# A change to a kernel

A Trainium2 kernel in Tile for eight cores. Each change is traced through the code before it is run; then its result is given, and at the end why.

## The inputs

From the reference program:

~~~python
kernel_name = 'mk_conv_preact_d2_conv_nchw512_53fb84'
~~~

The reference program's inputs, by name, type and shape, before any split over the cores:

~~~text
x: bfloat16 [8, 512, 64, 64]
L0_conv_w_q: bfloat16 [512, 512]
L0_conv_w_off1: bfloat16 [64]
L0_conv_b_off1: bfloat16 [64]
L0_conv_w_off2: bfloat16 [2, 64]
L0_conv_w_kv: bfloat16 [1024, 512]
L0_conv_w_out: bfloat16 [512, 512]
L0_conv_b_out: bfloat16 [512]
L1_conv_conv_w: bfloat16 [32, 512]
L1_conv_conv_b: bfloat16 [32]
L1_conv_dw_w: bfloat16 [32, 1, 3, 3]
L1_conv_dw_b: bfloat16 [32]
L1_conv_fc1_w: bfloat16 [256, 1024]
L1_conv_fc1_b: bfloat16 [256]
L1_conv_fc2_w: bfloat16 [1024, 256]
L1_conv_fc2_b: bfloat16 [1024]
L1_conv_de_w: bfloat16 [32, 1, 3, 3]
L1_conv_de_b: bfloat16 [32]
L1_conv_out_w: bfloat16 [512, 32]
L1_conv_out_b: bfloat16 [512]
~~~

## The kernel

This version passes the check below. Parts that the changes do not touch are left out, as marked.

~~~python
import contextlib
import numpy as np
from concourse import mybir, bass
from concourse.libnrt import (
    PhysicalAddress,
    get_dma_mask_from_physical,
    logical_to_physical_core_id,
)
BF = mybir.dt.bfloat16
F32 = mybir.dt.float32
U32 = mybir.dt.uint32
ACT = mybir.ActivationFunctionType
OP = mybir.AluOpType
AX = mybir.AxisListType
POOL = mybir.EngineType.Pool
NC_ = 8
GROUPS = [list(range(8))]
def input_shard_spec():
    return {}
def kernel(tc, ins, outs):
    nc = tc.nc
    out = outs[0]
    oc_view = out.rearrange("b c h w -> b c (h w)")
    ins = {n: h[:] for n, h in ins.items()}
    x = ins["x"]
    pid = nc.partition_id()
    tabs = [nc.dram_tensor(f"tab{m}", [8192, 64], BF) for m in range(4)]
# ... lines 28 to 33 left out
    for jt in range(2):
# ... lines 35 to 50 left out
    ):
        pa = stack.enter_context(tc.sbuf_pool(name="pa", bufs=1))
        wrk = pa
        nc.scalar.preload_act_table_set("natural_log_exp_and_others")
        def psS():
            return ps.tile([128, 1024], F32, name="S", tag="S")
        def psO():
            return ps.tile([128, 512], F32, name="O", tag="O")
        def psZ():
            return ps.tile([128, 512], F32, name="Z", tag="Z", bufs=1)
        def psW():
            return ps.tile([128, 512], F32, name="W", tag="W", bufs=1)
        ident_f = pa.tile([128, 128], F32, name="ident_f")
        nc.scalar.dma_start(out=ident_f[:], in_=ident_d[:])
        blk_f = cst.tile([128, 128], F32, name="blk_f")
        nc.scalar.dma_start(out=blk_f[:], in_=blk_d[:])
        xf = cst.tile([128, 4, 4096], BF, name="xf")
        xs = x[bass.ds(pid, 1)].rearrange("b (k p) h w -> p (b k) (h w)", p=128)
        wq_n = pa.tile([128, 4, 512], BF, name="wq_n")
        for k in range(4):
            for h in range(2):
                nc.sync.dma_start(out=xf[:, k, h * 2048 : h * 2048 + 2048], in_=xs[:, k, h * 2048 : h * 2048 + 2048])
            if k == 1:
                nc.sync.dma_start(out=wq_n[:], in_=ins["L0_conv_w_q"].rearrange("(t p) c -> p t c", p=128))
        woff1 = pa.tile([128, 1], F32, name="woff1")
        boff1 = pa.tile([128, 1], F32, name="boff1")
        w2b = pa.tile([128, 4], F32, name="w2b")
# ... lines 78 to 87 left out
        base_t = pa.tile([128, 32], F32, name="base_t")
        nc.sync.dma_start(out=base_t[:], in_=base_d[:])
        goff_t = pa.tile([128, 16], F32, name="goff_t")
        nc.sync.dma_start(out=goff_t[:], in_=goff_d[:])
        wkv_n = pa.tile([128, 8, 512], BF, name="wkv_n")
        nc.sync.dma_start(out=wkv_n[:], in_=ins["L0_conv_w_kv"].rearrange("(t p) c -> p t c", p=128))
        wo_n = pa.tile([128, 4, 512], BF, name="wo_n")
        nc.sync.dma_start(out=wo_n[:], in_=ins["L0_conv_w_out"].rearrange("(t p) c -> p t c", p=128))
        convw_n = pa.tile([32, 512], BF, name="convw_n")
        nc.sync.dma_start(out=convw_n[:], in_=ins["L1_conv_conv_w"])
        outw_n = pa.tile([128, 4, 32], BF, name="outw_n")
# ... lines 99 to 101 left out
        f1_n = pa.tile([128, 2, 160], BF, name="f1_n")
# ... lines 103 to 105 left out
        f2a_n = pa.tile([128, 256], BF, name="f2a_n")
        f2b_n = pa.tile([32, 256], BF, name="f2b_n")
        nc.sync.dma_start(out=f2a_n[:], in_=ins["L1_conv_fc2_w"][bass.ds(n0, 128), :])
        nc.sync.dma_start(out=f2b_n[:], in_=ins["L1_conv_fc2_w"][bass.ds(n1, 32), :])
        mask = cst.tile([128, 1], F32, name="mask")
        nc.sync.dma_start(out=mask[:], in_=msk_d[bass.ds(pid, 1), :].rearrange("o p -> p o"))
        f2brow = cst.tile([128, 160], BF, name="f2brow")
# ... lines 113 to 115 left out
        dwb = cst.tile([32, 1], F32, name="dwb")
        nc.gpsimd.dma_start(out=dwb[:], in_=ins["L1_conv_dw_b"].unsqueeze(1))
        dww = pa.tile([128, 9], BF, name="dww")
# ... lines 119 to 122 left out
        dew = pa.tile([128, 9], BF, name="dew")
        outb = cst.tile([128, 4], F32, name="outb")
        bout = cst.tile([128, 4], F32, name="bout")
        f1b = cst.tile([128, 2], F32, name="f1b")
        convb = cst.tile([32, 1], F32, name="convb")
        deb = cst.tile([32, 1], BF, name="deb")
# ... lines 129 to 137 left out
        ident = cst.tile([128, 128], BF, name="ident")
        nc.vector.tensor_copy(ident[:], ident_f[:])
        blk2_f = cst.tile([128, 128], F32, name="blk2_f")
        nc.vector.tensor_scalar(blk2_f[:], blk_f[:], 1.0 / 4096.0, None, op0=OP.mult)
        ones = cst.tile([128, 64], BF, name="ones")
        nc.gpsimd.memset(ones[:], 1.0)
        wqT = pa.tile([128, 4, 512], BF, name="wqT")
        wkvT = pa.tile([128, 4, 1024], BF, name="wkvT")
        woT = cst.tile([128, 4, 512], BF, name="woT")
        flip = [0]
        def evac(dst, src):
            flip[0] ^= 1
            if flip[0]:
                nc.vector.tensor_copy(dst, src)
            else:
                nc.scalar.copy(dst, src)
        def transpose_weight(dst, src, nt):
            for t0 in range(0, nt, 4):
                for k in range(4):
                    pt = ps.tile([128, 1024], BF, name="TO", tag="O")
                    for t in range(4):
                        nc.tensor.transpose(
                            pt[:, t * 128 : t * 128 + 128], src[:, t0 + t, k * 128 : k * 128 + 128], ident[:]
                        )
                    evac(dst[:, k, t0 * 128 : t0 * 128 + 512], pt[:, 0:512])
        transpose_weight(wqT, wq_n, 4)
        NB = 5
        st_b = pa.tile([128, 4, NB, 6], F32, name="st_b")
        mv = cst.tile([128, 4, 2], F32, name="mv")
        sa = cst.tile([128, 4], F32, name="sa")
        sq = cst.tile([128, 4], F32, name="sq")
        ND = NB * 512
        for k in range(4):
            for s in range(NB):
                nc.vector.bn_stats(st_b[:, k, s, :], xf[:, k, s * 512 : s * 512 + 512])
            junk = pa.tile([128, 4096 - ND], BF, name="junk", bufs=1)
            nc.scalar.activation(junk[:], xf[:, k, ND:], ACT.Copy, accum_out=sa[:, k : k + 1])
            junk2 = pa.tile([128, 4096 - ND], BF, name="junk2", tag="junk", bufs=1)
            nc.scalar.activation(junk2[:], xf[:, k, ND:], ACT.Square, accum_out=sq[:, k : k + 1])
            nc.vector.bn_aggr(mv[:, k, :], st_b[:, k].rearrange("p s d -> p (s d)"))
        me = cst.tile([128, 2, 4], F32, name="me")
        tmp4 = cst.tile([128, 4], F32, name="tmp4")
# ... lines 180 to 186 left out
        def group_norm(me_ap, ab, eps, wrk):
            pg = psW()
            nc.tensor.matmul(pg[:, 0:8], lhsT=blk_f[:], rhs=me_ap, start=True, stop=True)
            gs = wrk.tile([128, 2, 4], F32, name="gs")
            nc.vector.tensor_copy(gs[:].rearrange("p a b -> p (a b)"), pg[:, 0:8])
            t1 = wrk.tile([128, 4], F32, name="t1")
            nc.vector.tensor_tensor(t1[:], gs[:, 0, :], gs[:, 0, :], op=OP.mult)
            nc.vector.scalar_tensor_tensor(t1[:], gs[:, 1, :], eps, t1[:], op0=OP.add, op1=OP.subtract)
            nc.scalar.activation(t1[:], t1[:], ACT.Ln)
            nc.scalar.activation(ab[:, 0, :], t1[:], ACT.Exp, scale=-0.5)
            nc.vector.scalar_tensor_tensor(ab[:, 1, :], gs[:, 0, :], -1.0, ab[:, 0, :], op0=OP.mult, op1=OP.mult)
            return pg
        ab1 = cst.tile([128, 2, 4], F32, name="ab1")
        group_norm(me[:].rearrange("p a b -> p (a b)"), ab1, 1e-5, pa)
        for k in range(4):
            if k == 1:
                nc.scalar.activation(
                    xf[:, k, :], xf[:, k, :], ACT.Identity, bias=ab1[:, 1, k : k + 1], scale=ab1[:, 0, k : k + 1]
                )
            else:
                nc.vector.tensor_scalar(
                    xf[:, k, :], xf[:, k, :], ab1[:, 0, k : k + 1], ab1[:, 1, k : k + 1], op0=OP.mult, op1=OP.add
                )
        transpose_weight(wkvT, wkv_n, 8)
        transpose_weight(woT, wo_n, 4)
        cwT = cst.tile([128, 4, 32], BF, name="cwT")
        pt = ps.tile([128, 512], BF, name="T", tag="W", bufs=1)
        for k in range(4):
            nc.tensor.transpose(pt[:, k * 32 : k * 32 + 32], convw_n[:, k * 128 : k * 128 + 128], ident[0:32, 0:32])
        nc.vector.tensor_copy(cwT[:].rearrange("p a b -> p (a b)"), pt[:, 0:128])
        ow_rep = pa.tile([128, 4, 4, 32], BF, name="ow_rep")
        nc.vector.tensor_copy(ow_rep[:], outw_n[:].unsqueeze(2).broadcast_to([128, 4, 4, 32]))
        pt = ps.tile([128, 512], BF, name="T", tag="W", bufs=1)
        for t in range(4):
            nc.tensor.transpose(pt[:, t * 128 : t * 128 + 128], ow_rep[:, t].rearrange("p s c -> p (s c)"), ident[:])
        ow4 = pa.tile([128, 512], BF, name="ow4")
        nc.vector.tensor_copy(ow4[:], pt[:])
        pb = psW()
        for t in range(4):
            nc.tensor.matmul(
                pb[:, t : t + 1], lhsT=ow4[0:32, t * 128 : t * 128 + 128], rhs=deb[:], start=True, stop=True
            )
        cb = cst.tile([128, 4], F32, name="cb")
        nc.vector.tensor_tensor(cb[:], pb[:, 0:4], outb[:], op=OP.add)
        tap = pa.tile([128, 4], F32, name="tap")
# ... lines 232 to 244 left out
        owp = cst.tile([128, 4, 512], BF, name="owp")
        for ph in range(4):
            nc.vector.tensor_scalar(owp[:, ph, :], ow4[:], tap[:, ph : ph + 1], None, op0=OP.mult)
        f1a = cst.tile([128, 256], BF, name="f1a")
        f1e = cst.tile([32, 256], BF, name="f1e")
        pt = ps.tile([128, 512], BF, name="T", tag="W", bufs=1)
        for t in range(2):
            nc.tensor.transpose(pt[:, t * 128 : t * 128 + 128], f1_n[:, t, 0:128], ident[:])
            nc.tensor.transpose(pt[0:32, 256 + t * 128 : 256 + t * 128 + 128], f1_n[:, t, 128:160], ident[:])
        nc.vector.tensor_copy(f1a[:], pt[:, 0:256])
        nc.vector.tensor_scalar(f1e[:], pt[0:32, 256:512], mask[0:32, :], None, op0=OP.mult)
        f2T = cst.tile([128, 2, 160], BF, name="f2T")
        pt = ps.tile([128, 512], BF, name="T", tag="W", bufs=1)
        for t in range(2):
            nc.tensor.transpose(pt[:, t * 160 : t * 160 + 128], f2a_n[:, t * 128 : t * 128 + 128], ident[:])
            nc.tensor.transpose(
                pt[:, t * 160 + 128 : t * 160 + 160], f2b_n[:, t * 128 : t * 128 + 128], ident[0:32, 0:32]
            )
        ptv = pt[:, 0:320].rearrange("p (t n) -> p t n", t=2)
        nc.vector.tensor_copy(f2T[:, :, 0:128], ptv[:, :, 0:128])
        nc.vector.tensor_scalar(f2T[:, :, 128:160], ptv[:, :, 128:160], mask[:], None, op0=OP.mult)
        nc.vector.tensor_scalar(f2brow[:, 128:160], f2brow[:, 128:160], mask[:], None, op0=OP.mult)
        diag = cst.tile([128, 9, 32], BF, name="diag")
# ... lines 268 to 274 left out
        cws = [cst.tile([128, 4, 64], BF, name=f"cws{i}") for i in range(2)]
        for i in range(2):
            nc.gpsimd.memset(cws[i][:], 0.0)
        ybz = cst.tile([128, 1], F32, name="ybz")
        nc.gpsimd.memset(ybz[:], 0.0)
        ypad = [cst.tile([128, 10, 66], BF, name=f"ypad{i}") for i in range(2)]
        ystk = [cst.tile([128, 4, 32], BF, name=f"ystk{i}") for i in range(2)]
# ... lines 282 to 284 left out
        kvT = pa.tile([128, 2, 512], BF, name="kvT")
        kvf = pa.tile([128, 4, 256], BF, name="kvf")
        qcs = [cst.tile([128, 8, 512], BF, name=f"qc{m}") for m in range(4)]
        qts, gats = {}, {}
        def q_table(m, tbs):
            if 0 in tbs:
                qts[m] = pa.tile([128, 32, 128], BF, name="qt", bufs=4)
            qt = qts[m]
            tv = tabs[m][:].rearrange("(p t g) c -> p (t g c)", p=128, g=2)
            for tb in tbs:
                pS = psS()
                for t in range(8):
                    tt = tb * 8 + t
                    for k in range(4):
                        nc.tensor.matmul(
                            pS[:, t * 128 : t * 128 + 128],
                            lhsT=xf[:, k, tt::32],
                            rhs=wqT[:, k, m * 128 : m * 128 + 128],
                            start=(k == 0),
                            stop=(k == 3),
                        )
                nc.scalar.copy(qt[:, tb * 8 : tb * 8 + 8, :].rearrange("p t c -> p (t c)"), pS[:])
                if tb % 2:
                    lo = (tb - 1) * 1024
                    nc.sync.dma_start(
                        out=tv[:, lo : lo + 2048], in_=qt[:].rearrange("p t c -> p (t c)")[:, lo : lo + 2048]
                    )
        def q_gather(m):
            gat = pa.tile([128, 2, 2, 2, 3, 64], BF, name="gat", bufs=2)
            for jt in range(2):
                for g in range(2):
                    for r in range(2):
                        q = ((jt * 4 + m) * 2 + g) * 2 + r
                        nc.gpsimd.indirect_dma_start(
                            gat[:, jt, g, r].rearrange("p a c -> p (a c)"),
                            None,
                            tabs[m][:],
                            bass.IndirectOffsetOnAxis(ap=idx[:, q : q + 1], axis=0),
                        )
            gats[m] = gat
        def q_sum(m):
            gat = gats[m]
            for jt in range(2):
                q0 = (jt * 4 + m) * 2
                wv = wc[:, q0 : q0 + 2].rearrange("p g r c -> p (g r) c").unsqueeze(3).broadcast_to([128, 4, 2, 64])
                pr = pa.tile([128, 2, 4, 64], BF, name="pr", bufs=2)
                nc.vector.tensor_tensor(
                    pr[:].rearrange("p g (r a) c -> p (g r) a c", a=2),
                    gat[:, jt, :, :, 0:3:2, :].rearrange("p g r a c -> p (g r) a c"),
                    wv,
                    op=OP.mult,
                )
                h2 = pa.tile([128, 2, 2, 64], BF, name="h2", bufs=2)
                nc.vector.tensor_tensor(h2[:], pr[:, :, 0:2, :], pr[:, :, 2:4, :], op=OP.add)
                nc.vector.tensor_tensor(
                    kvT[:, jt, m * 128 : m * 128 + 128].rearrange("p (g c) -> p g c", g=2),
                    h2[:, :, 0, :],
                    h2[:, :, 1, :],
                    op=OP.add,
                )
        def q_feats(m):
            pt = ps.tile([128, 512], BF, name="T", tag="W", bufs=1)
            for jt in range(2):
                nc.tensor.transpose(
                    pt[:, jt * 128 : jt * 128 + 128], kvT[:, jt, m * 128 : m * 128 + 128], ident[:]
                )
            nc.vector.tensor_copy(kvf[:, m, :], pt[:, 0:256])
        def q_exchange(m, cc):
            qs = pa.tile([128, 8, 512], BF, name="qs", bufs=2)
            qv = qs[:].rearrange("c r (p t) -> c t (r p)", t=32)
            for tb in range(4):
                pt = ps.tile([128, 1024], BF, name="TO", tag="O")
                for t in range(8):
                    nc.tensor.transpose(pt[:, t * 128 : t * 128 + 128], qts[m][:, tb * 8 + t, :], ident[:])
                cp = nc.vector.tensor_copy if tb % 2 else nc.scalar.copy
                cp(qv[:, tb * 8 : tb * 8 + 8, :], pt[:].rearrange("c (t p) -> c t p", t=8))
            cc.remote_dma_broadcast_einops(qcs[m][:], qs[:], remote_sem=cc.sems[m], rearrange="R P S F -> S P R F")
            cc.wait_inc(cc.sems[m], 16, acquire=[qcs[m][:]])
        kv_mine = cst.tile([128, 4, 512], BF, name="kv_mine")
        pkv = {}
        def kv_part(m):
            if m == 0:
                pkv["k"], pkv["v"] = psS(), psS()
            pk, pv = pkv["k"], pkv["v"]
            for jt in range(2):
                nc.tensor.matmul(
                    pv[:, jt * 512 : jt * 512 + 512],
                    lhsT=kvf[:, m, jt * 128 : jt * 128 + 128],
                    rhs=wkvT[:, m, 512:1024],
                    start=(m == 0),
                    stop=(m == 3),
                )
            if m == 3:
                for ot in range(4):
                    for k in range(4):
                        nc.tensor.matmul(
                            pk[:, ot * 256 : ot * 256 + 256],
                            lhsT=wkvT[:, k, ot * 128 : ot * 128 + 128],
                            rhs=kvf[:, k, :],
                            start=(k == 0),
                            stop=(k == 3),
                        )
        def kv_store():
            pk, pv = pkv["k"], pkv["v"]
            nc.vector.tensor_scalar(
                kv_mine[:, :, 0:256], pk[:].rearrange("p (m j) -> p m j", m=4), 0.125, None, op0=OP.mult
            )
            nc.scalar.copy(
                kv_mine[:, :, 256:512].rearrange("p m (t c) -> p t m c", t=2),
                pv[:].rearrange("p (t m c) -> p t m c", t=2, m=4),
            )
        with tc.collective(replica_groups=GROUPS, shared_outs=[t[:] for t in qcs], sems=4) as cc:
            with tc.manual_schedule():
                xds = xf[:].rearrange("p k (h w) -> p k h w", w=64)
                tg = pa.tile([128, 4, 256], F32, name="tg")
                for m2 in range(2):
                    pq = psO()
                    for mm in range(2):
                        m = m2 * 2 + mm
                        for k in range(4):
                            nc.tensor.matmul(
                                pq[:, mm * 256 : mm * 256 + 256],
                                lhsT=wqT[:, k, m * 128 : m * 128 + 128],
                                rhs=xds[:, k, ::4, ::4],
                                start=(k == 0),
                                stop=(k == 3),
                            )
                    nc.scalar.activation(
                        tg[:, 2 * m2 : 2 * m2 + 2, :].rearrange("p a b -> p (a b)"), pq[:], ACT.Gelu, bias=boff1[:], scale=woff1[:]
                    )
                q_table(0, [0])
                po = psW()
                for jt in range(2):
                    for m in range(4):
                        c0 = (jt * 4 + m) * 4
                        nc.tensor.matmul(
                            po[:, c0 : c0 + 4], lhsT=tg[:, m, jt * 128 : jt * 128 + 128], rhs=w2b[:], start=True, stop=True
                        )
                off = pa.tile([128, 32], F32, name="off")
                th = nc.scalar.activation(off[:], po[:, 0:32], ACT.Tanh)
                pl = nc.scalar.preload_act_table_set("natural_log_exp_and_others")
                tc.add_manual_dep(
                    pl.ins,
                    th.ins.name,
                    mybir.DependencyInfo(mybir.DependencyClass.Sync, mybir.DependencyReason.DATA),
                    reason="table set for the attention phase",
                )
                pp = pa.tile([128, 32], F32, name="pp")
                nc.vector.scalar_tensor_tensor(pp[:], off[:], 4.0 * 64.0 / 15.0, base_t[:], op0=OP.mult, op1=OP.add)
                fl = pa.tile([128, 32], F32, name="fl")
                nc.vector.tensor_scalar(fl[:], pp[:], -0.5, 0.0, op0=OP.add, op1=OP.max)
                nc.vector.tensor_scalar(fl[:], fl[:], 62.0, 8388608.0, op0=OP.min, op1=OP.add)
                nc.vector.tensor_scalar(fl[:], fl[:], -8388608.0, None, op0=OP.add)
                flv = fl[:].rearrange("p (q d) -> p q d", d=2)
                idf = pa.tile([128, 16, 2], F32, name="idf")
                nc.vector.scalar_tensor_tensor(idf[:, :, 0], flv[:, :, 0], 64.0, flv[:, :, 1], op0=OP.mult, op1=OP.add)
                nc.vector.scalar_tensor_tensor(idf[:, :, 0], idf[:, :, 0], 2.0, goff_t[:], op0=OP.mult, op1=OP.add)
                nc.vector.tensor_scalar(idf[:, :, 1], idf[:, :, 0], 128.0, None, op0=OP.add)
                idx = pa.tile([128, 32], U32, name="idx")
                nc.vector.tensor_copy(idx[:], idf[:].rearrange("p a b -> p (a b)"))
                wt = pa.tile([128, 2, 32], F32, name="wt")
                nc.vector.tensor_tensor(wt[:, 0, :], fl[:], pp[:], op=OP.subtract)
                nc.vector.tensor_scalar(wt[:, 1, :], wt[:, 0, :], 1.0, None, op0=OP.add)
                wneg = pa.tile([128, 2, 32], F32, name="wneg")
                nc.vector.tensor_scalar(wneg[:], wt[:], -1.0, None, op0=OP.mult)
                nc.vector.tensor_tensor(wt[:], wt[:], wneg[:], op=OP.max)
                nc.vector.tensor_scalar(wt[:], wt[:], -1.0, 1.0, op0=OP.mult, op1=OP.add)
                nc.vector.tensor_scalar(wt[:], wt[:], 0.0, None, op0=OP.max)
                wtv = wt[:].rearrange("p n (q d) -> p n q d", d=2)
                wc = pa.tile([128, 16, 2, 2], BF, name="wc")
                for r in range(2):
                    for c in range(2):
                        nc.vector.tensor_tensor(wc[:, :, r, c], wtv[:, r, :, 0], wtv[:, c, :, 1], op=OP.mult)
                q_table(0, [1, 2, 3])
                q_gather(0)
                q_table(1, [0, 1, 2, 3])
                q_gather(1)
                q_table(2, [0, 1, 2, 3])
                q_gather(2)
                q_table(3, [0, 1])
                q_sum(0)
                q_feats(0)
                q_table(3, [2, 3])
                q_gather(3)
                q_exchange(0, cc)
                q_sum(1)
                q_feats(1)
                q_exchange(1, cc)
                q_exchange(2, cc)
                q_sum(2)
                q_feats(2)
                kv_part(0)
                kv_part(1)
                q_exchange(3, cc)
                kv_part(2)
                q_sum(3)
                q_feats(3)
                kv_part(3)
                kv_store()
        xkv = xf[:].rearrange("p m (b n) -> p m b n", n=512)
        with tc.collective(replica_groups=GROUPS, shared_outs=[xf[:]], sems=4) as cc:
            for m in range(4):
                cc.remote_dma_broadcast_einops(
                    xkv[:, m], kv_mine[:, m, :], remote_sem=cc.sems[m], repeat="R p f -> S p R f"
                )
                cc.wait_inc(cc.sems[m], 16, acquire=[xkv[:, m]])
        stack.close()
        wrk = stack.enter_context(tc.sbuf_pool(name="pb", bufs=2, reuse_waits="tile"))
        x2s, sts, y1s, atts, Ps, SS, heads = {}, {}, {}, {}, {}, {}, {}
        NST = 7
        stg = [wrk.tile([128, 7, 512], BF, name=f"stg{i}", bufs=1) for i in range(NST)]
        yas = [wrk.tile([128, 8, 64], F32, name=f"ya{i}", bufs=1) for i in range(2)]
        salls = [wrk.tile([128, 8, 8], F32, name=f"sall{i}", bufs=1) for i in range(8)]
        def S(b, m):
            P = wrk.tile([128, 2, 2, 512], BF, name="P", tag="P", bufs=3)
# ... lines 500 to 511 left out
        def Z(b, m):
            P = Ps[b, m]
# ... lines 514 to 523 left out
            lz = wrk.tile([128, 512], F32, name="lz", bufs=1)
            nc.scalar.activation(lz[:], pZ[:], ACT.Ln)
            rz = wrk.tile([128, 512], F32, name="rz")
            nc.scalar.activation(rz[:], lz[:], ACT.Exp, scale=-1.0)
            Ps[b, m] = (P, rz)
        def O(b, m):
            P, rz = Ps.pop((b, m))
            if m == 0:
                atts[b] = wrk.tile([128, 4, 512], BF, name="att", bufs=1)
# ... lines 533 to 544 left out
        def X(b):
            xc = wrk.tile([128, 4, 512], BF, name="xc", bufs=5)
            nc.sync.dma_start(
                out=xc[:], in_=x[b].rearrange("(k p) h w -> p k (h w)", p=128)[:, :, bass.ds(pid * 512, 512)]
            )
            x2s[b] = xc
        def W(b, ots):
            x2 = x2s[b]
            att = atts[b]
            if 0 in ots:
                sts[b] = wrk.tile([128, 2, 4], F32, name="st")
# ... lines 556 to 575 left out
        def Wsq(b):
            st, x2 = sts[b], x2s[b]
            for ot in range(4):
                jk = wrk.tile([128, 512], BF, name="jk")
# ... lines 580 to 591 left out
        def Wsend(b):
            st = sts[b]
            sa_ = salls[b]
            cc.remote_dma_broadcast_einops(
                sa_[:], st[:].rearrange("p a b -> p (a b)"), remote_sem=cc.sems[b], repeat="R p f -> S p R f"
            )
            done = 4 * (b - 2) + 1
            if done > 0:
                for d in copied[done - 1]:
                    after(cc.last_trigger, d, "slots free")
            cc.wait_inc(cc.sems[b], 16, acquire=[sa_[:]])
            sts[b] = sa_
        def H1a(b):
            me2 = wrk.tile([128, 8], F32, name="me2")
            nc.vector.tensor_reduce(out=me2[:], in_=sts[b][:].rearrange("p r f -> p f r"), op=OP.add, axis=AX.X)
            heads[b] = me2
        def H1b(b):
            me2 = heads[b]
            pg = psW()
            nc.tensor.matmul(pg[:, 0:8], lhsT=blk2_f[:], rhs=me2[:], start=True, stop=True)
            gs = wrk.tile([128, 2, 4], F32, name="gs")
            nc.vector.tensor_copy(gs[:].rearrange("p a b -> p (a b)"), pg[:, 0:8])
            t1 = wrk.tile([128, 4], F32, name="t1")
            nc.vector.tensor_tensor(t1[:], gs[:, 0, :], gs[:, 0, :], op=OP.mult)
            nc.vector.scalar_tensor_tensor(t1[:], gs[:, 1, :], 1e-5, t1[:], op0=OP.add, op1=OP.subtract)
            heads[b] = pg, gs, t1
        def H1c(b):
            pg, gs, t1 = heads[b]
            ab = wrk.tile([128, 2, 4], F32, name="ab2")
            nc.scalar.activation(t1[:], t1[:], ACT.Ln)
            nc.scalar.activation(ab[:, 0, :], t1[:], ACT.Exp, scale=-0.5)
            nm = wrk.tile([128, 4], BF, name="nm")
            nc.vector.scalar_tensor_tensor(nm[:], gs[:, 0, :], -1.0, ab[:, 0, :], op0=OP.mult, op1=OP.mult)
            cw = cws[b % 2]
            nc.vector.tensor_tensor(cw[:, :, 0:32], cwT[:], ab[:, 0, :].unsqueeze(2).broadcast_to([128, 4, 32]), op=OP.mult)
            heads[b] = cw, nm, pg
# ... lines 628 to 643 left out
        def H3(b):
# ... lines 645 to 657 left out
            ydc = wrk.tile([32, 160], BF, name="ydc")
# ... lines 659 to 661 left out
        def H4(b):
            ydc = heads[b]
            pt = ps.tile([128, 512], BF, name="T", tag="W", bufs=1)
            nc.tensor.transpose(pt[:, 0:32], ydc[:, 0:128], ident[0:32, 0:32])
            nc.tensor.transpose(pt[0:32, 32:64], ydc[:, 128:160], ident[0:32, 0:32])
            yd = wrk.tile([128, 2, 32], BF, name="yd")
            nc.vector.tensor_copy(yd[:, 0, :], pt[:, 0:32])
            nc.vector.tensor_copy(yd[0:32, 1, :], pt[0:32, 32:64])
            heads[b] = yd
        def H5(b):
# ... lines 672 to 688 left out
            y1 = wrk.tile([128, 64], F32, name="y1")
# ... lines 690 to 697 left out
        def T2a(b):
            ysum = wrk.tile([128, 64], F32, name="ysum")
            nc.vector.tensor_reduce(out=ysum[:], in_=y1s[b][:].rearrange("p r f -> p f r"), op=OP.add, axis=AX.X)
            yr = wrk.tile([128, 2, 4, 32], BF, name="yr")
# ... lines 702 to 731 left out
        def after(later, earlier, why):
            tc.add_manual_dep(
                later.ins,
                earlier.ins.name,
                mybir.DependencyInfo(mybir.DependencyClass.Sync, mybir.DependencyReason.DATA),
                reason=why,
            )
        copied = []
        def T3(b, ot):
            yk = ystk[b % 2]
            fo = wrk.tile([128, 512], BF, name="fo", bufs=4)
# ... lines 743 to 785 left out
        def run(f, b, *a):
            if 0 <= b < 8:
                f(b, *a)
        bufs = [t[:] for t in salls + yas + stg]
# ... lines 790 to 832 left out
~~~

## The check

Each version is built for the chip and then run in the instruction-level simulator with its race detector on. The run must end, and the outputs must be finite and agree with the reference within bounds. A version can fail by a data race, a semaphore race, a deadlock, NaN or inf, wrong values, a read of memory that it has not written, or a refusal by the build. The simulator fills memory that was never written with NaN and refuses most reads of bytes that still belong to an earlier tile. Tile gives a tile its slot at its first write; tiles of one tag take their slots in the order in which the code first writes them, while other ready work may be reordered; a deadlock over slots is found when the kernel is built. The race detector takes semaphore waits and drains, with what follows from them, as order. Queue order serves between TensorE's matmuls and transposes, except in the row-tile case below; on another engine it does not order a compute instruction's write after an earlier compute instruction's read, whatever the distance. It also counts as data races, when nothing orders them, two engines on one PSUM bank and 32-partition quadrant, reads included; two matmuls from different row tiles of one tiling mode into one bank and quadrant; and two Pool instructions in which different Q7 cores both read or both write the same 16 partitions, the cores being counted from each operand's start partition. A wait on an engine's compute instruction covers its earlier compute instructions. Most reads of SBUF or PSUM bytes last written under another tensor's name are refused, padding included.

## Change 1, to the kernel above

~~~diff
--- before.py
+++ after.py
@@ -70,8 +70,7 @@
         for k in range(4):
             for h in range(2):
                 nc.sync.dma_start(out=xf[:, k, h * 2048 : h * 2048 + 2048], in_=xs[:, k, h * 2048 : h * 2048 + 2048])
-            if k == 1:
-                nc.sync.dma_start(out=wq_n[:], in_=ins["L0_conv_w_q"].rearrange("(t p) c -> p t c", p=128))
+        nc.sync.dma_start(out=wq_n[:], in_=ins["L0_conv_w_q"].rearrange("(t p) c -> p t c", p=128))
         woff1 = pa.tile([128, 1], F32, name="woff1")
         boff1 = pa.tile([128, 1], F32, name="boff1")
         w2b = pa.tile([128, 4], F32, name="w2b")
@@ -151,16 +150,15 @@
                 nc.vector.tensor_copy(dst, src)
             else:
                 nc.scalar.copy(dst, src)
-        def transpose_weight(dst, src, nt):
-            for t0 in range(0, nt, 4):
-                for k in range(4):
-                    pt = ps.tile([128, 1024], BF, name="TO", tag="O")
-                    for t in range(4):
-                        nc.tensor.transpose(
-                            pt[:, t * 128 : t * 128 + 128], src[:, t0 + t, k * 128 : k * 128 + 128], ident[:]
-                        )
-                    evac(dst[:, k, t0 * 128 : t0 * 128 + 512], pt[:, 0:512])
-        transpose_weight(wqT, wq_n, 4)
+        def transpose_weight(dst, src, t0):
+            for k in range(4):
+                pt = ps.tile([128, 1024], BF, name="TO", tag="O")
+                for t in range(4):
+                    nc.tensor.transpose(
+                        pt[:, t * 128 : t * 128 + 128], src[:, t0 + t, k * 128 : k * 128 + 128], ident[:]
+                    )
+                evac(dst[:, k, t0 * 128 : t0 * 128 + 512], pt[:, 0:512])
+        transpose_weight(wqT, wq_n, 0)
         NB = 5
         st_b = pa.tile([128, 4, NB, 6], F32, name="st_b")
         mv = cst.tile([128, 4, 2], F32, name="mv")
@@ -198,36 +196,12 @@
             return pg
         ab1 = cst.tile([128, 2, 4], F32, name="ab1")
         group_norm(me[:].rearrange("p a b -> p (a b)"), ab1, 1e-5, pa)
-        for k in range(4):
-            if k == 1:
-                nc.scalar.activation(
-                    xf[:, k, :], xf[:, k, :], ACT.Identity, bias=ab1[:, 1, k : k + 1], scale=ab1[:, 0, k : k + 1]
-                )
-            else:
-                nc.vector.tensor_scalar(
-                    xf[:, k, :], xf[:, k, :], ab1[:, 0, k : k + 1], ab1[:, 1, k : k + 1], op0=OP.mult, op1=OP.add
-                )
-        transpose_weight(wkvT, wkv_n, 8)
-        transpose_weight(woT, wo_n, 4)
         cwT = cst.tile([128, 4, 32], BF, name="cwT")
-        pt = ps.tile([128, 512], BF, name="T", tag="W", bufs=1)
-        for k in range(4):
-            nc.tensor.transpose(pt[:, k * 32 : k * 32 + 32], convw_n[:, k * 128 : k * 128 + 128], ident[0:32, 0:32])
-        nc.vector.tensor_copy(cwT[:].rearrange("p a b -> p (a b)"), pt[:, 0:128])
-        ow_rep = pa.tile([128, 4, 4, 32], BF, name="ow_rep")
-        nc.vector.tensor_copy(ow_rep[:], outw_n[:].unsqueeze(2).broadcast_to([128, 4, 4, 32]))
-        pt = ps.tile([128, 512], BF, name="T", tag="W", bufs=1)
-        for t in range(4):
-            nc.tensor.transpose(pt[:, t * 128 : t * 128 + 128], ow_rep[:, t].rearrange("p s c -> p (s c)"), ident[:])
-        ow4 = pa.tile([128, 512], BF, name="ow4")
-        nc.vector.tensor_copy(ow4[:], pt[:])
-        pb = psW()
-        for t in range(4):
-            nc.tensor.matmul(
-                pb[:, t : t + 1], lhsT=ow4[0:32, t * 128 : t * 128 + 128], rhs=deb[:], start=True, stop=True
-            )
         cb = cst.tile([128, 4], F32, name="cb")
-        nc.vector.tensor_tensor(cb[:], pb[:, 0:4], outb[:], op=OP.add)
+        owp = cst.tile([128, 4, 512], BF, name="owp")
+        f1a = cst.tile([128, 256], BF, name="f1a")
+        f1e = cst.tile([32, 256], BF, name="f1e")
+        f2T = cst.tile([128, 2, 160], BF, name="f2T")
         tap = pa.tile([128, 4], F32, name="tap")
         nc.gpsimd.memset(tap[:], 0.0)
         ktab = {(0, 0): 1, (1, 0): 2, (1, 1): 0}
@@ -242,28 +216,6 @@
                                 tap[32 * s : 32 * s + 32, py * 2 + px : py * 2 + px + 1],
                                 dew[32 * s : 32 * s + 32, ti : ti + 1],
                             )
-        owp = cst.tile([128, 4, 512], BF, name="owp")
-        for ph in range(4):
-            nc.vector.tensor_scalar(owp[:, ph, :], ow4[:], tap[:, ph : ph + 1], None, op0=OP.mult)
-        f1a = cst.tile([128, 256], BF, name="f1a")
-        f1e = cst.tile([32, 256], BF, name="f1e")
-        pt = ps.tile([128, 512], BF, name="T", tag="W", bufs=1)
-        for t in range(2):
-            nc.tensor.transpose(pt[:, t * 128 : t * 128 + 128], f1_n[:, t, 0:128], ident[:])
-            nc.tensor.transpose(pt[0:32, 256 + t * 128 : 256 + t * 128 + 128], f1_n[:, t, 128:160], ident[:])
-        nc.vector.tensor_copy(f1a[:], pt[:, 0:256])
-        nc.vector.tensor_scalar(f1e[:], pt[0:32, 256:512], mask[0:32, :], None, op0=OP.mult)
-        f2T = cst.tile([128, 2, 160], BF, name="f2T")
-        pt = ps.tile([128, 512], BF, name="T", tag="W", bufs=1)
-        for t in range(2):
-            nc.tensor.transpose(pt[:, t * 160 : t * 160 + 128], f2a_n[:, t * 128 : t * 128 + 128], ident[:])
-            nc.tensor.transpose(
-                pt[:, t * 160 + 128 : t * 160 + 160], f2b_n[:, t * 128 : t * 128 + 128], ident[0:32, 0:32]
-            )
-        ptv = pt[:, 0:320].rearrange("p (t n) -> p t n", t=2)
-        nc.vector.tensor_copy(f2T[:, :, 0:128], ptv[:, :, 0:128])
-        nc.vector.tensor_scalar(f2T[:, :, 128:160], ptv[:, :, 128:160], mask[:], None, op0=OP.mult)
-        nc.vector.tensor_scalar(f2brow[:, 128:160], f2brow[:, 128:160], mask[:], None, op0=OP.mult)
         diag = cst.tile([128, 9, 32], BF, name="diag")
         nc.gpsimd.memset(diag[:], 0.0)
         for s in range(2):
@@ -282,6 +234,42 @@
         for i in range(2):
             nc.gpsimd.memset(ypad[i][:], 0.0)
             nc.gpsimd.memset(ystk[i][:], 0.0)
+        def prep_rest():
+            pt = ps.tile([128, 512], BF, name="T", tag="W", bufs=1)
+            for k in range(4):
+                nc.tensor.transpose(pt[:, k * 32 : k * 32 + 32], convw_n[:, k * 128 : k * 128 + 128], ident[0:32, 0:32])
+            nc.vector.tensor_copy(cwT[:].rearrange("p a b -> p (a b)"), pt[:, 0:128])
+            ow_rep = pa.tile([128, 4, 4, 32], BF, name="ow_rep")
+            nc.vector.tensor_copy(ow_rep[:], outw_n[:].unsqueeze(2).broadcast_to([128, 4, 4, 32]))
+            pt = ps.tile([128, 512], BF, name="T", tag="W", bufs=1)
+            for t in range(4):
+                nc.tensor.transpose(pt[:, t * 128 : t * 128 + 128], ow_rep[:, t].rearrange("p s c -> p (s c)"), ident[:])
+            ow4 = pa.tile([128, 512], BF, name="ow4")
+            nc.vector.tensor_copy(ow4[:], pt[:])
+            pb = psW()
+            for t in range(4):
+                nc.tensor.matmul(
+                    pb[:, t : t + 1], lhsT=ow4[0:32, t * 128 : t * 128 + 128], rhs=deb[:], start=True, stop=True
+                )
+            nc.vector.tensor_tensor(cb[:], pb[:, 0:4], outb[:], op=OP.add)
+            for ph in range(4):
+                nc.vector.tensor_scalar(owp[:, ph, :], ow4[:], tap[:, ph : ph + 1], None, op0=OP.mult)
+            pt = ps.tile([128, 512], BF, name="T", tag="W", bufs=1)
+            for t in range(2):
+                nc.tensor.transpose(pt[:, t * 128 : t * 128 + 128], f1_n[:, t, 0:128], ident[:])
+                nc.tensor.transpose(pt[0:32, 256 + t * 128 : 256 + t * 128 + 128], f1_n[:, t, 128:160], ident[:])
+            nc.vector.tensor_copy(f1a[:], pt[:, 0:256])
+            nc.vector.tensor_scalar(f1e[:], pt[0:32, 256:512], mask[0:32, :], None, op0=OP.mult)
+            pt = ps.tile([128, 512], BF, name="T", tag="W", bufs=1)
+            for t in range(2):
+                nc.tensor.transpose(pt[:, t * 160 : t * 160 + 128], f2a_n[:, t * 128 : t * 128 + 128], ident[:])
+                nc.tensor.transpose(
+                    pt[:, t * 160 + 128 : t * 160 + 160], f2b_n[:, t * 128 : t * 128 + 128], ident[0:32, 0:32]
+                )
+            ptv = pt[:, 0:320].rearrange("p (t n) -> p t n", t=2)
+            nc.vector.tensor_copy(f2T[:, :, 0:128], ptv[:, :, 0:128])
+            nc.vector.tensor_scalar(f2T[:, :, 128:160], ptv[:, :, 128:160], mask[:], None, op0=OP.mult)
+            nc.vector.tensor_scalar(f2brow[:, 128:160], f2brow[:, 128:160], mask[:], None, op0=OP.mult)
         kvT = pa.tile([128, 2, 512], BF, name="kvT")
         kvf = pa.tile([128, 4, 256], BF, name="kvf")
         qcs = [cst.tile([128, 8, 512], BF, name=f"qc{m}") for m in range(4)]
@@ -310,7 +298,7 @@
                         out=tv[:, lo : lo + 2048], in_=qt[:].rearrange("p t c -> p (t c)")[:, lo : lo + 2048]
                     )
         def q_gather(m):
-            gat = pa.tile([128, 2, 2, 2, 3, 64], BF, name="gat", bufs=2)
+            gat = pa.tile([128, 2, 2, 2, 3, 64], BF, name="gat", bufs=4)
             for jt in range(2):
                 for g in range(2):
                     for r in range(2):
@@ -359,13 +347,16 @@
                 cp = nc.vector.tensor_copy if tb % 2 else nc.scalar.copy
                 cp(qv[:, tb * 8 : tb * 8 + 8, :], pt[:].rearrange("c (t p) -> c t p", t=8))
             cc.remote_dma_broadcast_einops(qcs[m][:], qs[:], remote_sem=cc.sems[m], rearrange="R P S F -> S P R F")
-            cc.wait_inc(cc.sems[m], 16, acquire=[qcs[m][:]])
         kv_mine = cst.tile([128, 4, 512], BF, name="kv_mine")
+        kpart = pa.tile([128, 1024], F32, name="kpart")
         pkv = {}
         def kv_part(m):
             if m == 0:
-                pkv["k"], pkv["v"] = psS(), psS()
-            pk, pv = pkv["k"], pkv["v"]
+                pkv["v"] = psS()
+            pv = pkv["v"]
+            if m == 2 or m == 3:
+                pk = psS()
+                ks = (0, 1, 2) if m == 2 else (3,)
             for jt in range(2):
                 nc.tensor.matmul(
                     pv[:, jt * 512 : jt * 512 + 512],
@@ -375,119 +366,156 @@
                     stop=(m == 3),
                 )
             if m == 3:
-                for ot in range(4):
+                nc.scalar.copy(
+                    kv_mine[:, :, 256:512].rearrange("p m (t c) -> p t m c", t=2),
+                    pv[:].rearrange("p (t m c) -> p t m c", t=2, m=4),
+                )
+            if m < 2:
+                return
+            for ot in range(4):
+                for k in ks:
+                    nc.tensor.matmul(
+                        pk[:, ot * 256 : ot * 256 + 256],
+                        lhsT=wkvT[:, k, ot * 128 : ot * 128 + 128],
+                        rhs=kvf[:, k, :],
+                        start=(k == ks[0]),
+                        stop=(k == ks[-1]),
+                    )
+            if m == 2:
+                nc.vector.tensor_scalar(kpart[:], pk[:], 0.125, None, op0=OP.mult)
+            else:
+                nc.vector.scalar_tensor_tensor(
+                    kv_mine[:, :, 0:256],
+                    pk[:].rearrange("p (m j) -> p m j", m=4),
+                    0.125,
+                    kpart[:].rearrange("p (m j) -> p m j", m=4),
+                    op0=OP.mult,
+                    op1=OP.add,
+                )
+        xkv = xf[:].rearrange("p m (b n) -> p m b n", n=512)
+        xds = xf[:].rearrange("p k (h w) -> p k h w", w=64)
+        xd = pa.tile([128, 4, 256], BF, name="xd")
+        tg = pa.tile([128, 4, 256], F32, name="tg")
+        with (
+            tc.collective(replica_groups=GROUPS, shared_outs=[t[:] for t in qcs] + [xf[:]], sems=8) as cc,
+            tc.manual_schedule(),
+        ):
+            for k in range(4):
+                xdk = xd[:, k, :].rearrange("p (h w) -> p h w", w=16)
+                if k % 2:
+                    nc.scalar.activation(
+                        xdk, xds[:, k, ::4, ::4], ACT.Identity, bias=ab1[:, 1, k : k + 1], scale=ab1[:, 0, k : k + 1]
+                    )
+                else:
+                    nc.vector.tensor_scalar(
+                        xdk, xds[:, k, ::4, ::4], ab1[:, 0, k : k + 1], ab1[:, 1, k : k + 1], op0=OP.mult, op1=OP.add
+                    )
+            for k in range(4):
+                if k == 1:
+                    nc.scalar.activation(
+                        xf[:, k, :], xf[:, k, :], ACT.Identity, bias=ab1[:, 1, k : k + 1], scale=ab1[:, 0, k : k + 1]
+                    )
+                else:
+                    nc.vector.tensor_scalar(
+                        xf[:, k, :], xf[:, k, :], ab1[:, 0, k : k + 1], ab1[:, 1, k : k + 1], op0=OP.mult, op1=OP.add
+                    )
+            for m2 in range(2):
+                pq = psO()
+                for mm in range(2):
+                    m = m2 * 2 + mm
                     for k in range(4):
                         nc.tensor.matmul(
-                            pk[:, ot * 256 : ot * 256 + 256],
-                            lhsT=wkvT[:, k, ot * 128 : ot * 128 + 128],
-                            rhs=kvf[:, k, :],
+                            pq[:, mm * 256 : mm * 256 + 256],
+                            lhsT=wqT[:, k, m * 128 : m * 128 + 128],
+                            rhs=xd[:, k, :],
                             start=(k == 0),
                             stop=(k == 3),
                         )
-        def kv_store():
-            pk, pv = pkv["k"], pkv["v"]
-            nc.vector.tensor_scalar(
-                kv_mine[:, :, 0:256], pk[:].rearrange("p (m j) -> p m j", m=4), 0.125, None, op0=OP.mult
+                nc.scalar.activation(
+                    tg[:, 2 * m2 : 2 * m2 + 2, :].rearrange("p a b -> p (a b)"),
+                    pq[:],
+                    ACT.Gelu,
+                    bias=boff1[:],
+                    scale=woff1[:],
+                )
+            po = psW()
+            for jt in range(2):
+                for m in range(4):
+                    c0 = (jt * 4 + m) * 4
+                    nc.tensor.matmul(
+                        po[:, c0 : c0 + 4], lhsT=tg[:, m, jt * 128 : jt * 128 + 128], rhs=w2b[:], start=True, stop=True
+                    )
+            off = pa.tile([128, 32], F32, name="off")
+            th = nc.scalar.activation(off[:], po[:, 0:32], ACT.Tanh)
+            pl = nc.scalar.preload_act_table_set("natural_log_exp_and_others")
+            tc.add_manual_dep(
+                pl.ins,
+                th.ins.name,
+                mybir.DependencyInfo(mybir.DependencyClass.Sync, mybir.DependencyReason.DATA),
+                reason="table set for the attention phase",
             )
-            nc.scalar.copy(
-                kv_mine[:, :, 256:512].rearrange("p m (t c) -> p t m c", t=2),
-                pv[:].rearrange("p (t m c) -> p t m c", t=2, m=4),
-            )
-        with tc.collective(replica_groups=GROUPS, shared_outs=[t[:] for t in qcs], sems=4) as cc:
-            with tc.manual_schedule():
-                xds = xf[:].rearrange("p k (h w) -> p k h w", w=64)
-                tg = pa.tile([128, 4, 256], F32, name="tg")
-                for m2 in range(2):
-                    pq = psO()
-                    for mm in range(2):
-                        m = m2 * 2 + mm
-                        for k in range(4):
-                            nc.tensor.matmul(
-                                pq[:, mm * 256 : mm * 256 + 256],
-                                lhsT=wqT[:, k, m * 128 : m * 128 + 128],
-                                rhs=xds[:, k, ::4, ::4],
-                                start=(k == 0),
-                                stop=(k == 3),
-                            )
-                    nc.scalar.activation(
-                        tg[:, 2 * m2 : 2 * m2 + 2, :].rearrange("p a b -> p (a b)"), pq[:], ACT.Gelu, bias=boff1[:], scale=woff1[:]
-                    )
-                q_table(0, [0])
-                po = psW()
-                for jt in range(2):
-                    for m in range(4):
-                        c0 = (jt * 4 + m) * 4
-                        nc.tensor.matmul(
-                            po[:, c0 : c0 + 4], lhsT=tg[:, m, jt * 128 : jt * 128 + 128], rhs=w2b[:], start=True, stop=True
-                        )
-                off = pa.tile([128, 32], F32, name="off")
-                th = nc.scalar.activation(off[:], po[:, 0:32], ACT.Tanh)
-                pl = nc.scalar.preload_act_table_set("natural_log_exp_and_others")
-                tc.add_manual_dep(
-                    pl.ins,
-                    th.ins.name,
-                    mybir.DependencyInfo(mybir.DependencyClass.Sync, mybir.DependencyReason.DATA),
-                    reason="table set for the attention phase",
-                )
-                pp = pa.tile([128, 32], F32, name="pp")
-                nc.vector.scalar_tensor_tensor(pp[:], off[:], 4.0 * 64.0 / 15.0, base_t[:], op0=OP.mult, op1=OP.add)
-                fl = pa.tile([128, 32], F32, name="fl")
-                nc.vector.tensor_scalar(fl[:], pp[:], -0.5, 0.0, op0=OP.add, op1=OP.max)
-                nc.vector.tensor_scalar(fl[:], fl[:], 62.0, 8388608.0, op0=OP.min, op1=OP.add)
-                nc.vector.tensor_scalar(fl[:], fl[:], -8388608.0, None, op0=OP.add)
-                flv = fl[:].rearrange("p (q d) -> p q d", d=2)
-                idf = pa.tile([128, 16, 2], F32, name="idf")
-                nc.vector.scalar_tensor_tensor(idf[:, :, 0], flv[:, :, 0], 64.0, flv[:, :, 1], op0=OP.mult, op1=OP.add)
-                nc.vector.scalar_tensor_tensor(idf[:, :, 0], idf[:, :, 0], 2.0, goff_t[:], op0=OP.mult, op1=OP.add)
-                nc.vector.tensor_scalar(idf[:, :, 1], idf[:, :, 0], 128.0, None, op0=OP.add)
-                idx = pa.tile([128, 32], U32, name="idx")
-                nc.vector.tensor_copy(idx[:], idf[:].rearrange("p a b -> p (a b)"))
-                wt = pa.tile([128, 2, 32], F32, name="wt")
-                nc.vector.tensor_tensor(wt[:, 0, :], fl[:], pp[:], op=OP.subtract)
-                nc.vector.tensor_scalar(wt[:, 1, :], wt[:, 0, :], 1.0, None, op0=OP.add)
-                wneg = pa.tile([128, 2, 32], F32, name="wneg")
-                nc.vector.tensor_scalar(wneg[:], wt[:], -1.0, None, op0=OP.mult)
-                nc.vector.tensor_tensor(wt[:], wt[:], wneg[:], op=OP.max)
-                nc.vector.tensor_scalar(wt[:], wt[:], -1.0, 1.0, op0=OP.mult, op1=OP.add)
-                nc.vector.tensor_scalar(wt[:], wt[:], 0.0, None, op0=OP.max)
-                wtv = wt[:].rearrange("p n (q d) -> p n q d", d=2)
-                wc = pa.tile([128, 16, 2, 2], BF, name="wc")
-                for r in range(2):
-                    for c in range(2):
-                        nc.vector.tensor_tensor(wc[:, :, r, c], wtv[:, r, :, 0], wtv[:, c, :, 1], op=OP.mult)
-                q_table(0, [1, 2, 3])
-                q_gather(0)
-                q_table(1, [0, 1, 2, 3])
-                q_gather(1)
-                q_table(2, [0, 1, 2, 3])
-                q_gather(2)
-                q_table(3, [0, 1])
-                q_sum(0)
-                q_feats(0)
-                q_table(3, [2, 3])
-                q_gather(3)
-                q_exchange(0, cc)
-                q_sum(1)
-                q_feats(1)
-                q_exchange(1, cc)
-                q_exchange(2, cc)
-                q_sum(2)
-                q_feats(2)
-                kv_part(0)
-                kv_part(1)
-                q_exchange(3, cc)
-                kv_part(2)
-                q_sum(3)
-                q_feats(3)
-                kv_part(3)
-                kv_store()
-        xkv = xf[:].rearrange("p m (b n) -> p m b n", n=512)
-        with tc.collective(replica_groups=GROUPS, shared_outs=[xf[:]], sems=4) as cc:
+            pp = pa.tile([128, 32], F32, name="pp")
+            nc.vector.scalar_tensor_tensor(pp[:], off[:], 4.0 * 64.0 / 15.0, base_t[:], op0=OP.mult, op1=OP.add)
+            fl = pa.tile([128, 32], F32, name="fl")
+            nc.vector.tensor_scalar(fl[:], pp[:], -0.5, 0.0, op0=OP.add, op1=OP.max)
+            nc.vector.tensor_scalar(fl[:], fl[:], 62.0, 8388608.0, op0=OP.min, op1=OP.add)
+            nc.vector.tensor_scalar(fl[:], fl[:], -8388608.0, None, op0=OP.add)
+            flv = fl[:].rearrange("p (q d) -> p q d", d=2)
+            idf = pa.tile([128, 16, 2], F32, name="idf")
+            nc.vector.scalar_tensor_tensor(idf[:, :, 0], flv[:, :, 0], 64.0, flv[:, :, 1], op0=OP.mult, op1=OP.add)
+            nc.vector.scalar_tensor_tensor(idf[:, :, 0], idf[:, :, 0], 2.0, goff_t[:], op0=OP.mult, op1=OP.add)
+            nc.vector.tensor_scalar(idf[:, :, 1], idf[:, :, 0], 128.0, None, op0=OP.add)
+            idx = pa.tile([128, 32], U32, name="idx")
+            nc.vector.tensor_copy(idx[:], idf[:].rearrange("p a b -> p (a b)"))
+            q_table(0, [0, 1, 2, 3])
+            q_gather(0)
+            wt = pa.tile([128, 2, 32], F32, name="wt")
+            nc.vector.tensor_tensor(wt[:, 0, :], fl[:], pp[:], op=OP.subtract)
+            nc.vector.tensor_scalar(wt[:, 1, :], wt[:, 0, :], 1.0, None, op0=OP.add)
+            wneg = pa.tile([128, 2, 32], F32, name="wneg")
+            nc.vector.tensor_scalar(wneg[:], wt[:], -1.0, None, op0=OP.mult)
+            nc.vector.tensor_tensor(wt[:], wt[:], wneg[:], op=OP.max)
+            nc.vector.tensor_scalar(wt[:], wt[:], -1.0, 1.0, op0=OP.mult, op1=OP.add)
+            nc.vector.tensor_scalar(wt[:], wt[:], 0.0, None, op0=OP.max)
+            wtv = wt[:].rearrange("p n (q d) -> p n q d", d=2)
+            wc = pa.tile([128, 16, 2, 2], BF, name="wc")
+            for r in range(2):
+                for c in range(2):
+                    nc.vector.tensor_tensor(wc[:, :, r, c], wtv[:, r, :, 0], wtv[:, c, :, 1], op=OP.mult)
+            q_table(1, [0, 1, 2, 3])
+            q_gather(1)
+            q_table(2, [0, 1, 2, 3])
+            q_gather(2)
+            q_sum(0)
+            q_table(3, [0, 1, 2, 3])
+            q_gather(3)
+            q_sum(1)
+            q_feats(0)
+            q_exchange(0, cc)
+            q_feats(1)
+            transpose_weight(wkvT, wkv_n, 0)
+            q_exchange(1, cc)
+            transpose_weight(wkvT, wkv_n, 4)
+            q_sum(2)
+            q_exchange(2, cc)
+            q_feats(2)
+            kv_part(0)
+            kv_part(1)
+            kv_part(2)
+            q_exchange(3, cc)
+            q_sum(3)
+            q_feats(3)
+            kv_part(3)
+            for m in range(4):
+                cc.wait_inc(cc.sems[m], 16, acquire=[qcs[m][:]])
             for m in range(4):
                 cc.remote_dma_broadcast_einops(
-                    xkv[:, m], kv_mine[:, m, :], remote_sem=cc.sems[m], repeat="R p f -> S p R f"
-                )
-                cc.wait_inc(cc.sems[m], 16, acquire=[xkv[:, m]])
+                    xkv[:, m], kv_mine[:, m, :], remote_sem=cc.sems[4 + m], repeat="R p f -> S p R f"
+                )
+            for m in range(4):
+                cc.wait_inc(cc.sems[4 + m], 16, acquire=[xkv[:, m]])
+            transpose_weight(woT, wo_n, 0)
+            prep_rest()
         stack.close()
         wrk = stack.enter_context(tc.sbuf_pool(name="pb", bufs=2, reuse_waits="tile"))
         x2s, sts, y1s, atts, Ps, SS, heads = {}, {}, {}, {}, {}, {}, {}
~~~

### Trace

1. The hunks, in order.
 - The `wq_n` load moves behind all eight `xf` loads.
 - `transpose_weight` takes a start tile `t0` and does one group of four (tag O).
 - The in-place normalisation of `xf`, the `wkvT` and `woT` transposes, and the `cwT`, `ow4`, `cb`, `owp`, `f1a`, `f1e`, `f2T` work leave their place. The `cst` tiles are still created there. `prep_rest` holds the small work (tag W).
 - `gat` goes from `bufs=2` to `bufs=4`.
 - `wait_inc` leaves `q_exchange`.
 - `kv_part` splits the K product at m=2 and m=3, with a new tile `kpart`; `kv_store` is gone (tag S).
 - New `xd`. One collective with `qcs` and `xf` as shared outputs and 8 semaphores replaces two with 4 each. Everything up to `prep_rest()` sits in the manual schedule.

2. `wq_n`: one write under one name, still issued before `transpose_weight(wqT, wq_n, 0)`. With `t0=0` the destination is columns 0 to 511, all of `wqT`. Closed.

3. `wkvT`: calls with 0 and 4 fill columns 0..511 and 512..1023, reading `wkv_n` tiles 0..3 and 4..7. First reader: `kv_part(0)`, `rhs=wkvT[:, m, 512:1024]`, printed after both calls. `kv_part(2)` reads `ot*128`, at most column 511. `woT` is filled before `stack.close()`. Closed by call order.

4. `xd`: each k takes the stride-4 samples of raw `xf`, 16x16 = 256 values, with the same scale and bias. Could the in-place pass run first and normalise twice? All four `xd` writes are printed before it. For k=3 ScalarE reads `xf[:, 3]` for `xd` and VectorE then overwrites it; both name the tile, so a dependency is drawn. For k=0 both are on VectorE, and the same tracking covers write after read. The matmul gets `rhs=xd[:, k, :]`, 256 bf16, contiguous. Closed.

5. Do names exist when called? `q_gather(0)` needs `idx`, built just before; `q_sum(0)` needs `wc`, built before `q_table(1, ...)`. `q_feats(0)` follows `q_sum(0)`, and each m has the order gather, sum, feats. `q_exchange(m)` needs only `qts[m]`; four buffers hold four tables. `kv_part(0..2)` come after `q_feats(2)`, and `kv_part(3)` after `q_feats(3)`. Closed.

6. PSUM tag S: 2 banks per tile. Tags Z and W have one one-bank buffer each; the pool line that gives S and O their count is left out. Two S slots must exist, since the old code held `pkv["k"], pkv["v"]` together. New sequence: `pv` is written first at m=0 (slot A), `pk` at m=2 (slot B, freed by the `kpart` write), `pk` at m=3. Can that third tile wait on a `pv` that is never freed? `pv` gets its last matmuls, then `nc.scalar.copy(kv_mine[:, :, 256:512]...)`, and only then is `pk` first written, although `psS()` is called earlier. Slot A or B is reachable. No cycle.

7. Accumulation: `pv[:, jt*512...]` is one bank per jt, with start at m=0 and stop at m=3; nothing else starts in those banks. In `pk`, ot=0 and ot=1 share a bank (256 fp32 each). Group ot=0 runs k=0,1,2 to its stop before ot=1 starts; the start clears bits, not data, as the Trainium skill's PSUM page says. At m=3 `ks=(3,)` gives start and stop both true. Sum: 0.125*(k0+k1+k2) + 0.125*k3, the first part kept in fp32. Right value.

8. The VectorE `scalar_tensor_tensor` has `pk` in PSUM and `kpart` in SBUF, so one PSUM tensor, and output in SBUF. The page's limit of one tensor input from PSUM is met. `kpart` is fully written (1024 columns) at m=2. `kv_mine` columns 0..255 come from VectorE and 256..511 from ScalarE, all before the sends. Closed.

9. `qs` has `bufs=2`: exchange 2 reuses exchange 0's slot, and the receive wait no longer stands between. Is the source still being read? That wait concerned `qcs`; the slot release follows the send's own access of `qs[:]`, a tracked tile. The printed lines show no use of the receive wait for this. Closed by that tracking.

10. Semaphores: `sems[0..3]` serve the `qcs` sends and `sems[4..7]` the `xf` sends, `cc.sems[4 + m]` on both sides. Each gets one round and one wait for 16. No wait can be met by another round. The total is 8, as before.

11. The main question: may a peer write `xf` while this core still reads it? Formerly the second collective's entry covered `xf` after the last read. Now entry comes before the normalisation and the tables. Follow the chain: the last `xf` reads are the matmuls of `q_table(3, [0, 1, 2, 3])`. They feed `qts[3]`, whose tiles are transposed into `qs`, whose send raises `sems[3]` on every core. A peer sends `xkv` only after the loop `cc.wait_inc(cc.sems[m], 16, acquire=[qcs[m][:]])` for m=0..3. Sixteen means all eight senders arrived, this core among them.

12. Are earlier reads covered? Tables 0..2 precede on TensorE, whose matmuls complete in program order, and the `xd` reads and in-place writes precede those by dependency. The chain reaches every local access.

13. Is the send ordered behind the wait on the sender? No tile dependency links `qcs` to `kv_mine`; there is the written order in the manual schedule. That holds if wait and trigger share a queue, which is not printed. `Wsend` shows `cc.wait_inc` following `cc.last_trigger`, with `after(cc.last_trigger, d, "slots free")` announcing freed slots through a received semaphore; this scheme makes sense only where later triggers sit behind waits. Residual risk.

14. Could the ready signal for `xf` deadlock? At entry it depends on this core's earlier accesses (loads, statistics), which need no peer. The waits come after all sends of their round on each core, so no cycle between cores.

15. Space: `gat` adds 2 x 3072, `kpart` 4096, `xd` 2048, so 12288 B. Big `pa` tiles: qt 32768, qs 16384, gat 12288, weights and their transposes 31616, tg and kpart 8192, xd 2048, kvT and kvf 4096, junk 3072, pr, h2, ow_rep and ow4 5120, with small ones about 118000. `cst`: xf and qcs 65536, the rest about 22000. Total near 205500 B of about 208 KiB; over 5 KiB spare.

16. `prep_rest`: tag W with one buffer; each tile is copied out before the next is written, and `pb` is read into `cb`. `tap` is finished before the block, and `ow_rep` and `ow4` live in `pa`, still open. Later readers of `owp`, `f1a`, `f2T` come after. Closed.

17. Weighing: no certain fault. The riskiest new access is the remote write into `xf` inside the collective that also reads it; it is closed by the `wait_inc` loop over `sems[0..3]` ahead of the sends. The forecast is a pass, with a race on `xf` as the main alternative.

Verdict before the run: it passes the check (chance of passing: 73 in 100).

### Result

The version failed with a data race.

~~~text
concourse.bass_interp.WorkerRaceCondition: Worker process crashed during simulation: 1 (exit code 1), 2 (exit code 1), 4 (exit code 1), 6 (exit code 1), 7 (exit code 1), 8 (exit code 1)
Worker 1 raised bass_rust.RaceCondition: Multi-core race on xf_120: prior op issued by core 0, current op issued by core 3 (detected on core 0)
WRITE(xf_120) without proper synchronization with prior op READ(xf_120) which is core 0 DVE instruction #39, but this WRITE is only synchronized with core 0 DVE instructions through #25.
Prior Instruction I-349 : DVE TensorScalarPtr wait:S[DVE_88]>=38 out=[dt.bfloat16@xd_342_set:[[1024, 128], [1, 256]]] in=[dt.bfloat16@xf_120_set:[[16384, 128], [256, 16], [4, 16]], dt.float32@ab1_272_set:[[8, 128], [1, 1]], dt.float32@ab1_272_set+4:[[8, 128], [1, 1]]] op0=AluOpType.mult reverse0=False op1=AluOpType.add reverse1=False apply_transpose=False is_tensor_scalar_addr=False is_scalar_tensor_tensor=False is_tensor_tensor_scan=False negate_second_output=False  update:S[DVE_88]++1 layer=timed_kernel
Current Instruction I-1376 :  PL RemoteDMABroadcastHostgenTriggerAnt wait:S[Activation_88]>=47 out=[dt.bfloat16@xf_120_set:[[16384, 128], [1, 4096]]] in=[dt.bfloat16@kv_mine_340_set:[[2048, 128], [1, 512]]] contiguous_bytes=1024 remote_sem=105 remote_sem_name=collective_4_88 local_sem_update=SyncUpdate(sync_type='semaphore', id=170, ant_name='DMAHOSTGEN1_88', update_mode='sem-add-imm', update_value=16, update_reg=None) src_stride_d=0 src_stride_i=262144 src_stride_j=0 dst_stride_s=1024 dst_stride_i=262144 dst_stride_j=0 dim_i=128 dim_j=1 dst_shared=False cce=0 cce_dtype=0 replica_group_size=8  [cut]
Prior Instruction Traceback:
File "kernel.py", line 410, in kernel
nc.vector.tensor_scalar(
Current Instruction Traceback:
File "kernel.py", line 512, in kernel
cc.r
~~~

## Trying a fix

Core 3's I-1376, the Pool broadcast of `kv_mine` into `xf`, races on core 0 with I-349, DVE #39, which reads raw `xf` into `xd`. The write is synchronized with core 0's DVE only through #25. The current traceback is cut at `cc.r`. The change put both in one collective, so only the `qcs` round could separate them. `cc.wait_inc(cc.sems[m], 16, acquire=[qcs[m][:]])` executes nothing; it delays later uses of `qcs[m]`. The sends touch `kv_mine` and `xf`, and the printed Activation wait is local. Step 13 left this risk open. The repair here is to hold the `xf` sends until all 16 counts of each exchange arrive. Blocking there keeps the single collective and the late waits; the `xkv` waits have no later send in this collective to hold.

~~~diff
--- before.py
+++ after.py
@@ -508,5 +508,5 @@
             kv_part(3)
             for m in range(4):
-                cc.wait_inc(cc.sems[m], 16, acquire=[qcs[m][:]])
+                cc.wait_inc(cc.sems[m], 16, acquire=[qcs[m][:]], block_collective=True)
             for m in range(4):
                 cc.remote_dma_broadcast_einops(
~~~

Pool now waits for every core's exchanges before sending into `xf`. Exchange 3 follows the `qts[3]` matmuls, which follow the in-place writes and the `xd` reads, so I-349 is covered. All gathers and exchange sends precede these waits, so no core should wait for a send queued behind its own wait. Counts and space stay unchanged. A second race hidden by this one, or an acquire conflict with blocking, remains possible, but a pass is more likely. Chance of passing: 86 in 100.

The patched version passed the check.

The run confirms that executed waits on `sems[0..3]` ahead of the sends close the race; the patched version was not run on a chip. It cures the fault and keeps the merged collective, giving up only sends into `xf` that start before the `qcs` round has arrived. Exchange 3 follows every table by the code, so blocking on `sems[3]` only might suffice; no run tested that. No other printed wait shows a need for blocking.

## Why change 1 failed

The deciding rule comes from the tools' source: `cc.wait_inc` by default only declares a count; this core's later accesses of the acquired buffer wait for it, but it does not by itself hold back the collective's later sends that neither use an acquired buffer nor are ordered after such a use. No access of `qcs[m]` stands between the loop and the sends, so a peer never observes that this core is done with `xf`.

Before the change the `xf` pushes had a collective of their own, entered after the last local read, and that entry kept them apart. With `block_collective=True` the wait runs on Pool and holds the collective's later sends, so the missing order is added.

On a chip a core running ahead could overwrite `xf` while a slower core still builds tables from it. The code settles that nothing holds the push back, so a chip could be harmed too; how often is not run.

The trace in hindsight. Steps 11 and 13 went wrong. Step 11 says a peer sends `xkv` "only after the loop" of `cc.wait_inc`, treating the call as executed. Step 13 doubted the link, then leaned on `Wsend`, which proves nothing here: its `wait_inc` does not block either. The printed signs were `acquire=[qcs[m][:]]`, which limits who waits, and the absence of any use of `qcs` between the loop and the sends. Step 17 rested on the same loop, though it named the race on `xf` as the alternative.

Step 14 speaks of waits that no engine executed there; the patched version does execute them, after all exchange sends, and passes. Step 12's chain holds within a core but never reaches the peer's trigger. Step 9 says that the receive wait "no longer stands between" the exchanges, but the call executed nothing in the old place either; its conclusion about `qs` does not need one.

To carry over. When two collectives are merged and a later push targets a buffer that peers still read, find an executed wait that the push is ordered after, for counts that the peers raise after their last read of the buffer: for example `block_collective=True`, or an access of an acquired buffer on which the push depends or behind which it is queued. By default a `cc.wait_inc` does not by itself hold back the collective's later sends that neither use an acquired buffer nor are ordered after such a use.
